# A change to a kernel

A Trainium2 kernel in Tile. Each change is traced through the code before it is run; then its result is given, and at the end why.

## The inputs

From the reference program:

~~~python
kernel_name = 'mk_adj_preln_d4_adj_64_105c52'
~~~

The reference program's inputs, by name, type and shape:

~~~text
x: float32 [3327, 64]
adj: float32 [3327, 3327]
L0_gnn_att_W: float32 [128, 1]
L0_gnn_att_b: float32 [1]
L1_gnn_weight: float32 [64, 64]
L1_gnn_bias: float32 [64]
L2_gnn_W_gat: float32 [64, 64]
L2_gnn_a_gat: float32 [128, 1]
L2_gnn_w_ih_e: float32 [192, 128]
L2_gnn_w_hh_e: float32 [192, 64]
L2_gnn_b_ih_e: float32 [192]
L2_gnn_b_hh_e: float32 [192]
L2_gnn_w_ih_n: float32 [192, 64]
L2_gnn_w_hh_n: float32 [192, 64]
L2_gnn_b_ih_n: float32 [192]
L2_gnn_b_hh_n: float32 [192]
L3_gnn_r: float32 [1]
L3_gnn_w_att: float32 [128, 1]
L3_gnn_b_att: float32 [1]
~~~

## The kernel

This version passes the check below. Parts that the changes do not touch are left out, as marked.

~~~python
import math
from contextlib import ExitStack
import concourse.bass as bass
import concourse.tile as tile
from concourse import mybir
from concourse.masks import make_identity
from concourse._compat import with_exitstack
F32 = mybir.dt.float32
BF = mybir.dt.bfloat16
F16 = mybir.dt.float16
F8 = mybir.dt.float8e4
AF = mybir.ActivationFunctionType
OP = mybir.AluOpType
AX = mybir.AxisListType
PSUM = bass.MemoryType.PSUM
N = 3327
P = 128
T = 26
NP = T * P
D = 64
BK = 416
LN2 = math.log(2.0)
MIN_NORM = 1e-15
CLIP = 1.0 - 1e-7
LN_EPS = 1e-5
G0, G1, G2, G3 = -0.3851200397, -1.4315723663, 0.0289761757, 1.8129648238
SX = 2.0 ** 14
X2_MIN = 22.0
ARTANH_CLIP = 0.5 * math.log((2.0 - 2.0 ** -23) * 2.0 ** 23)
def f16_parts(x):
    import struct
    parts = []
    for _ in range(3):
        parts.append(struct.unpack("<e", struct.pack("<e", x - sum(parts)))[0])
    return parts
@with_exitstack
def tile_gnn4(ctx: ExitStack, tc: tile.TileContext, x, adjT, att0, b0, w1, bias1, w_gat, a_gat,
              wih_e, whh_e, bih_e, bhh_e, wih_n, whh_n, bih_n, bhh_n, r3, att3, b3, out):
    nc = tc.nc
    V, G, A, PE = nc.vector, nc.gpsimd, nc.scalar, nc.tensor
    const = ctx.enter_context(tc.tile_pool(name="const", bufs=1))
# ... lines 42 to 48 stand in the diff
        t = const.tile([P, 1], F32, name=name)
        V.memset(t, value)
        return t
    one_c = column(1.0, "one_c")
    tiny_c = column(1e-19, "tiny_c")
    spare = const.tile([P, 1], F32, name="spare")
    nodes = const.tile([P, T], F32, name="nodes")
    V.memset(nodes, 1.0)
    G.affine_select(out=nodes, in_=nodes, pattern=[[-P, T]], compare_op=OP.is_gt, fill=0.0,
                    base=N, channel_multiplier=-1)
    shift_c = column(G2 - G1, "shift_c")
    X = const.tile([P, T, D], F32, name="X")
    X2 = X.rearrange("p (h t) d -> p h t d", h=2)
    dcol = const.tile([P, T], F32, name="dcol")
    with nc.allow_non_contiguous_dma(reason="the diagonal"):
        nc.scalar.dma_start(dcol, bass.AP(tensor=adjT.tensor, offset=adjT.offset,
# ... lines 65 to 71 stand in the diff
        s0 = pool.tile(list(src.shape), F32, name=name)
        rc = pool.tile(list(src.shape), F32, name=name + "_r")
        A.activation(s0, src, AF.Sqrt)
        V.reciprocal(rc, s0)
        V.tensor_mul(rc, rc, src)
        V.tensor_add(s0, s0, rc)
        V.tensor_scalar(s0, s0, 0.5, None, op0=OP.mult)
# ... lines 79 to 100 stand in the diff
            pt = psum.tile([P, 4 * P], F32, name="pt")
            for k in range(n):
                PE.transpose(pt[:rows, k * P:(k + 1) * P], src[:, t0 + k, :], ident)
            A.activation(dst[:, t0 * P:(t0 + n) * P], pt[:rows, :n * P], AF.Copy)
    def to_rows(psum, src, rows, use):
        per = 512 // rows
        for t0 in range(0, T, per):
            n = min(per, T - t0)
            pt = psum.tile([P, 512], F32, name="pt")
            for k in range(n):
                PE.transpose(pt[:, k * rows:(k + 1) * rows], src[:, (t0 + k) * P:(t0 + k + 1) * P],
                             ident[:rows, :rows])
            use(t0, n, pt[:, :n * rows].rearrange("p (t d) -> p t d", d=rows))
    def split3(pool, src, name):
        shape = list(src.shape)
        rest = pool.tile(shape, F32, name=name + "_rest")
        parts = []
        for k in range(3):
            part = pool.tile(shape, BF, name=f"{name}_{k}")
            V.tensor_copy(part, src if k == 0 else rest)
            if k < 2:
                V.tensor_sub(rest, src if k == 0 else rest, part)
            parts.append(part)
        return parts
    def drop_diagonal(a, b, c0, w):
        lo, hi = max(b * P, c0), min((b + 1) * P, c0 + w)
        if lo < hi:
            s = a[:, lo - c0:hi - c0]
            G.tensor_tensor(s, s, offdiag[:, lo - b * P:hi - b * P], op=OP.mult,
                            **({"saturate": False} if a.dtype == F8 else {}))
    def move(tp, hs, x2, m, s, q, r, min_norm2, um, maxn2, isqc):
        def dot(a, b_, name):
# ... lines 133 to 135 left out
            V.reduce_sum(o, prod, axis=AX.X)
            return o
        def axpby(a, xx, b_, yy, name):
            o = tp.tile([P, T, D], F32, name=name)
            o2 = tp.tile([P, T, D], F32, name="prod", bufs=2)
            V.tensor_mul(o, xx, wide(a))
            V.tensor_mul(o2, yy, wide(b_))
# ... lines 143 to 145 left out
        V.scalar_tensor_tensor(ca, ca, 2.0, s, op0=OP.mult, op1=OP.subtract)
        if q is not None:
            V.tensor_sub(ca, ca, q)
        bx = tp.tile([P, T], F32, name="bx")
        V.tensor_scalar(bx, x2, -1.0, 1.0, op0=OP.mult, op1=OP.add)
        vv = axpby(ca, hs, bx, m, "vv")
        f = tp.tile([P, T], F32, name="f")
        V.tensor_scalar(f, bx, MIN_NORM, None, op0=OP.max)
        th = tp.tile([P, T], F32, name="th")
        if r is None:
            V.tensor_mul(vv, vv, wide(f))
            p2 = dot(vv, vv, "p2")
            by = tp.tile([P, T], F32, name="by")
            V.tensor_scalar(by, p2, -1.0, 1.0, op0=OP.mult, op1=OP.add)
# ... lines 160 to 163 left out
            V.tensor_scalar(t, x2, min_norm2, None, op0=OP.max)
            t = sqrt_(tp, t, "ts")
# ... lines 166 to 172 left out
            V.tensor_mul(second, hs, wide(th))
            point, p2, bp = vv, p2, by
        else:
            t = dot(vv, vv, "t")
            V.tensor_scalar(t, t, 1e-8, None, op0=OP.max)
            t = sqrt_(tp, t, "ts")
# ... lines 179 to 183 left out
            V.tensor_mul(vv, vv, wide(th))
            point, second, p2, bp = hs, vv, x2, bx
        y2 = dot(second, second, "y2")
        xy = dot(point, second, "xy")
        V.tensor_scalar(xy, xy, 2.0, 1.0, op0=OP.mult, op1=OP.add)
# ... lines 189 to 192 left out
        V.tensor_add(y2, y2, xy)
        V.tensor_scalar(y2, y2, MIN_NORM, None, op0=OP.max)
        V.reciprocal(y2, y2)
        V.tensor_mul(res, res, wide(y2))
        n2 = dot(res, res, "n2")
        V.tensor_scalar(n2, n2, maxn2, None, op0=OP.max)
        n2 = sqrt_(tp, n2, "ns")
        V.reciprocal(n2, n2)
        V.tensor_scalar(n2, n2, 1.0 - 0.004, 1.0, op0=OP.mult, op1=OP.min)
        if isqc is not None:
            V.tensor_scalar(n2, n2, isqc, None, op0=OP.mult)
        V.tensor_mul(res, res, wide(n2))
        V.tensor_add(X, X, res)
    ident_bf = const.tile([P, P], BF, name="ident_bf")
    G.tensor_copy(ident_bf, ident)
    ident_h = const.tile([P, P], F16, name="ident_h")
    G.tensor_copy(ident_h, ident)
    pick = const.tile([3 * T, T], BF, name="pick")
    V.memset(pick, 1.0)
    G.affine_select(out=pick, in_=pick, pattern=[[-3, T]], compare_op=OP.is_ge, fill=0.0,
# ... lines 213 to 222 stand in the diff
        if r is None:
            for t, value in ((cc, 1.0), (sqc, 1.0), (isqc, 1.0), (um, 0.0), (maxn2, min_norm2)):
# ... lines 225 to 230 stand in the diff
            V.reciprocal(isqc, sqc)
            V.tensor_scalar(um, sqc, min_norm / MIN_NORM, None, op0=OP.mult)
            V.tensor_scalar(maxn2, cc, min_norm2, None, op0=OP.mult)
        return wlr, bcol, cc, sqc, isqc, um, maxn2
    def hyperbolic_series(r, params, ok, masks=None, done=None):
        KE = D + 9
        W = 512
        with ExitStack() as st:
            pers = st.enter_context(tc.tile_pool(name="hs", bufs=1))
            Xr = pers.tile([P, T, D], F32, name="Xr")
            X0 = pers.tile([P, T, 32], F32, name="X0")
            x2 = pers.tile([P, T], F32, name="x2")
            ia = pers.tile([P, T], F32, name="ia")
            XT = pers.tile([P, NP], F16, name="XT")
            XE = pers.tile([KE, NP], F16, name="XE")
            Xp = pers.tile([P, T, 2 * D + 9], F16, name="Xp")
            hi, lo, F = Xp[:, :, :D], Xp[:, :, D:2 * D], Xp[:, :, 2 * D:]
            LT = pers.tile([3 * T, P], BF, name="LT")
            right = pers.tile([P, T], F32, name="right")
            M = pers.tile([P, T, D], F32, name="M")
            M0, hm, mm = [pers.tile([P, T], F32, name=n) for n in ("M0", "hm", "mm")]
            root = pers.tile([P, T], F32, name="root")
            wlr, bcol, cc, sqc, isqc, um, maxn2 = params
            with tc.tile_pool(name="hsp", bufs=1) as tp, tc.tile_pool(name="hsps", bufs=2, space=PSUM) as ps:
                A.memzero(X0)
                Xe = tp.tile([P, T, KE], F16, name="Xe")
                E = Xe[:, :, D:]
                V.memset(E[:, :, 6:], SX)
                for k, part in enumerate(f16_parts((1.0 - 2.0 * G1) * SX)):
                    V.memset(F[:, :, 6 + k:7 + k], part)
                def parts3(x_, name, dtype):
                    o = tp.tile([P, T, 3], dtype, name=name)
                    lo = tp.tile([P, T], F32, name=name + "_r")
                    for k in range(3):
                        V.tensor_copy(o[:, :, k], x_ if k == 0 else lo)
                        if k < 2:
                            V.tensor_sub(lo, x_ if k == 0 else lo, o[:, :, k])
# ... lines 268 to 276 stand in the diff
                V.tensor_scalar(ax, x2, 1.0, None, op0=OP.subtract)
                V.reciprocal(ia, ax)
                ia2 = tp.tile([P, T], F32, name="ia2")
# ... lines 280 to 296 stand in the diff
                x0s = tp.tile([P, T], F32, name="x0s")
                V.tensor_scalar(x0s, x0, SX, None, op0=OP.mult)
                p0 = parts3(x0s, "p0", F16)
# ... lines 300 to 329 stand in the diff
                V.reduce_sum(ok, good, axis=AX.X)
            with tc.tile_pool(name="hsw", bufs=2) as wk, tc.tile_pool(name="hsps", bufs=2, space=PSUM) as ps, \
                    tc.tile_pool(name="hsacc", bufs=2, space=PSUM) as pa, \
                    tc.manual_schedule(engines={mybir.EngineType.Activation, mybir.EngineType.DVE,
                                                mybir.EngineType.PE, mybir.EngineType.Pool}):
                tiles = [(c0, min(W, NP - c0), b2) for c0 in range(0, NP, W) for b2 in range(T // 2)]
                K = len(tiles)
                XC, XF = {}, {}
                acc, acc0, leftB, adjs, sigs, Ls, ys, later = {}, {}, {}, {}, {}, {}, {}, {}
                def load(k):
                    c0, n, b2 = tiles[k]
                    adjs[k] = wk.tile([P, 2, W], F32, name="adj", bufs=4)[:, :, :n]
                    nc.sync.dma_start(adjs[k], adjT[2 * b2 * P:(2 * b2 + 2) * P, c0:c0 + n]
                                      .rearrange("(s p) i -> p s i", p=P))
                def columns(k):
                    c0, n, b2 = tiles[k]
                    XC[c0] = wk.tile([P, W], F16, name="XC")
                    for o in range(2):
                        nc.sync.dma_start(XC[c0][o * D:(o + 1) * D, :n], XT[:D, c0:c0 + n])
                def begin(k):
# ... lines 350 to 352 left out
                    for i in range(n // P):
                        t, cs = c0 // P + i, slice(i * P, (i + 1) * P)
                        PE.matmul(acc[c0][:, cs], pick[:, t:t + 1].to_broadcast([3 * T, P]), LT, start=True, stop=True)
                    for i in range(n // P):
                        t, cs = c0 // P + i, slice(i * P, (i + 1) * P)
                        PE.matmul(acc0[c0][:KE, cs], Xp[:, t, D:], ident_h, start=True, stop=True)
                def begin2(k):
# ... lines 360 to 362 left out
                    XF[c0] = wk.tile([KE, W], F16, name="XF")
                    A.activation(XF[c0][:, :n], acc0[c0][:KE, :n], AF.Copy)
                    if masks is None:
                        t0, nt = c0 // P, n // P
                        G.tensor_tensor(diag[:, c0:c0 + n].rearrange("p (t i) -> p t i", i=P),
                                        ident[:, None, :].to_broadcast([P, nt, P]),
                                        dcol[:, t0:t0 + nt, None].to_broadcast([P, nt, P]), op=OP.mult)
                def sigmoid(k):
                    c0, n, b2 = tiles[k]
                    sig = sigs[k] = wk.tile([P, 2, W], F32, name="sig", bufs=6)[:, :, :n]
                    for s in range(2):
                        A.activation(sig[:, s, :], leftB[c0][:, :n], AF.Sigmoid,
                                     bias=right[:, 2 * b2 + s:2 * b2 + s + 1])
                    if masks is None:
# ... lines 377 to 381 left out
                    G.tensor_tensor(sig, adj, sig, op=OP.mult)
                def products(k):
                    c0, n, b2 = tiles[k]
                    L = Ls[k] = ps.tile([P, 2, W], F32, name="L")[:, :, :n]
                    for s in range(2):
                        rows = slice((2 * b2 + s) * P, (2 * b2 + s + 1) * P)
                        PE.matmul(L[:, s, :], XT[:, rows], XC[c0][:, :n], start=True, stop=False)
                        PE.matmul(L[:, s, :], XE[:, rows], XF[c0][:, :n], start=False, stop=True)
                def square(k):
                    c0, n, b2 = tiles[k]
                    ys[k] = wk.tile([P, 2, W], F32, name="y")[:, :, :n]
                    A.activation(ys[k], Ls[k], AF.Square, scale=-0.5 / SX ** 2, bias=shift_c)
                def weights(k):
                    L, y, sig = Ls.pop(k), ys.pop(k), sigs[k]
                    V.scalar_tensor_tensor(L, y, G3, L, op0=OP.add, op1=OP.mult)
                    V.tensor_mul(sig, L, sig)
                def sums(k):
                    c0, n, b2 = tiles[k]
                    last = b2 == T // 2 - 1
                    for s in range(2):
                        PE.matmul(acc[c0][s * D:(s + 1) * D, :n], Xr[:, 2 * b2 + s, :], sigs[k][:, s, :],
# ... lines 403 to 413 left out
                def out_of(k, c0, n):
                    a = wk.tile([P, 2, W], F32, name="sum")
                    A.activation(a[:, 0, :n], acc[c0][:, :n], AF.Copy)
                    A.activation(a[:, 1, :n], acc0[c0][:, :n], AF.Copy)
                    later[k + 6] = lambda: back(k, c0, n, a)
                def back(k, c0, n, a):
                    for i in range(n // P):
                        cs = slice(i * P, (i + 1) * P)
                        PE.transpose(acc[c0][:, cs], a[:, 0, cs], ident)
                        PE.transpose(acc0[c0][:, cs], a[:, 1, cs], ident)
                    later[k + 7] = lambda: to_m(k, c0, n)
                def to_m(k, c0, n):
                    ts, nt = slice(c0 // P, (c0 + n) // P), n // P
# ... lines 427 to 429 left out
                    V.tensor_add(M[:, ts, :], pm[:, :, 1, :], a[:, :nt, :])
                    V.reduce_sum(M0[:, ts], acc0[c0][:, :n].rearrange("p (t q d) -> p t q d", q=4, d=32)[:, :, :, 0],
                                 axis=AX.X)
                    later[k + 8] = lambda: dot(k, ts, Xr, hm)
                def dot(k, ts, of, to):
                    prod = wk.tile([P, 4, D], F32, name="half")[:, :ts.stop - ts.start, :]
                    V.tensor_mul(prod, of[:, ts, :], M[:, ts, :])
                    V.reduce_sum(to[:, ts], prod, axis=AX.X)
                    if to is hm:
                        later[k + 9] = lambda: dot(k, ts, M, mm)
                if masks is None:
# ... lines 441 to 443 left out
                for k in range(-5, K + 10):
# ... lines 445 to 450 left out
                    if 0 <= k + 2 < K:
                        if masks is None and k + 5 < K:
                            load(k + 5)
                        sigmoid(k + 2)
                    if 0 <= k < K:
                        weights(k)
# ... lines 457 to 464 left out
            with tc.tile_pool(name="hse", bufs=1) as tp:
# ... lines 466 to 472 left out
                V.tensor_scalar(k1, ia, -0.25 * G0 / SX ** 2, None, op0=OP.mult)
                V.tensor_scalar(hm, hm, -0.125 * G0 / SX ** 2, None, op0=OP.mult)
# ... lines 475 to 480 left out
                V.tensor_scalar(bx, x2, -1.0, 1.0, op0=OP.mult, op1=OP.add)
                cx, bh = mul("cx", ca, x2), mul("bh", bx, hm)
# ... lines 483 to 492 left out
                if r is None:
# ... lines 494 to 497 left out
                    V.tensor_scalar(by, p2, -1.0, 1.0, op0=OP.mult, op1=OP.add)
                    V.tensor_scalar(g, by, MIN_NORM, None, op0=OP.max)
                    V.reciprocal(g, g)
                    V.tensor_mul(t, root, g)
# ... lines 502 to 506 left out
                    V.tensor_mul(y2, y2, x2)
                    V.scalar_tensor_tensor(vh, vh, f, th, op0=OP.mult, op1=OP.mult)
                else:
                    V.tensor_scalar(t, v2, 1e-8, None, op0=OP.max)
                    t = sqrt_(tp, t, "ts")
# ... lines 512 to 518 left out
                    p2 = x2
                V.tensor_scalar(vh, vh, 2.0, 1.0, op0=OP.mult, op1=OP.add)
# ... lines 521 to 527 left out
                if r is None:
# ... lines 529 to 540 left out
                n2 = mul("n2", ah, x2)
# ... lines 542 to 548 left out
                n2 = sqrt_(tp, n2, "ns")
                V.reciprocal(n2, n2)
                V.tensor_scalar(n2, n2, 1.0 - 0.004, 1.0, op0=OP.mult, op1=OP.min)
                V.tensor_scalar(n2, n2, isqc, None, op0=OP.mult)
# ... lines 553 to 557 left out
                parts = [slice(0, T)] if done is None else [slice(0, T // 2), slice(T // 2, T)]
                for ts in parts:
                    n = ts.stop - ts.start
                    for a, b in ((Xr, ah), (M, am)):
                        prod = tp.tile([P, n, D], F32, name="prod", bufs=2)
                        V.tensor_mul(prod, a[:, ts, :], b[:, ts, None].to_broadcast([P, n, D]))
                        V.tensor_add(X[:, ts, :], X[:, ts, :], prod)
                    if done is not None:
                        done(ts)
    def hyperbolic(att, b_att, r, min_norm, min_norm2):
        W = 2 * BK
        with ExitStack() as st:
            pers = st.enter_context(tc.tile_pool(name="hy", bufs=1))
            rows = pers.tile([P, T, D + 2], F32, name="rows")
# ... lines 572 to 576 left out
            right = pers.tile([P, T], F32, name="right")
# ... lines 578 to 582 left out
            isqc = None
            hs = rows[:, :, :D]
            x2 = rows[:, :, D]
            with tc.tile_pool(name="hyp", bufs=1) as tp, tc.tile_pool(name="hyps", bufs=2, space=PSUM) as ps:
                w_l = tp.tile([D, 1], F32, name="w_l")
                w_r = tp.tile([D, 1], F32, name="w_r")
                nc.sync.dma_start(w_l, att[:D])
                nc.sync.dma_start(w_r, att[D:])
                bcol = tp.tile([P, 1], F32, name="bcol")
                nc.scalar.dma_start(bcol, bcast_rows(b_att))
                w_lb = tp.tile([D, P], F32, name="w_lb")
                V.tensor_copy(w_lb, w_l.to_broadcast([D, P]))
                H = tp.tile([P, T, D], F32, name="H")
                norm_relu(tp, H)
                sq = tp.tile([P, T, D], F32, name="sq")
                V.tensor_mul(sq, H, H)
                V.reduce_sum(x2, sq, axis=AX.X)
                V.memset(floor, 1e-7)
                V.memset(maxn2, min_norm2)
                if r is None:
                    V.memset(um, min_norm)
                    V.memset(lns, 1.0)
                    V.memset(lnb, 0.0)
                    V.tensor_copy(hs, H)
                else:
                    cc = tp.tile([P, 1], F32, name="cc")
                    nc.scalar.dma_start(cc, bcast_rows(r))
                    V.tensor_mul(cc, cc, cc)
                    V.reciprocal(cc, cc)
                    sqc = sqrt_(tp, cc, "sqc")
                    isqc = pers.tile([P, 1], F32, name="isqc")
                    V.reciprocal(isqc, sqc)
                    V.tensor_scalar(um, sqc, min_norm, None, op0=OP.mult)
                    V.tensor_mul(lns, cc, sqc)
# ... lines 617 to 620 left out
                    V.tensor_scalar(maxn2, cc, min_norm2, None, op0=OP.mult)
                    V.tensor_max(floor, floor, maxn2)
                    V.tensor_scalar(hs, H, sqc, None, op0=OP.mult)
                    V.tensor_scalar(x2, x2, cc, None, op0=OP.mult)
                V.memset(rows[:, :, D + 1:], 1.0)
# ... lines 626 to 628 left out
                V.tensor_copy(rows2[:, :, D + 1], x2)
                z = tp.tile([P, T], F32, name="z")
                V.tensor_scalar(z, x2, floor, None, op0=OP.max)
                z = sqrt_(tp, z, "zs")
# ... lines 633 to 637 left out
                V.tensor_scalar(v, zc, -1.0, 1.0, op0=OP.mult, op1=OP.add)
                A.activation(lu, zc, AF.Ln, bias=one_c)
                A.activation(lv, v, AF.Ln)
                V.scalar_tensor_tensor(v, zc, 1.0, v, op0=OP.add, op1=OP.subtract)
                V.scalar_tensor_tensor(v, zc, 2.0, v, op0=OP.mult, op1=OP.subtract)
# ... lines 643 to 647 left out
                V.tensor_mul(xt, H, wide(z))
                to_columns(ps, LdT, rows, D + 2)
# ... lines 650 to 663 left out
                V.tensor_scalar(right, pr, bcol, None, op0=OP.add)
            with tc.tile_pool(name="hyadj", bufs=3) as ap, tc.tile_pool(name="hyw", bufs=2) as wk, \
                    tc.tile_pool(name="hyps", bufs=3, space=PSUM) as ps, \
                    tc.tile_pool(name="hyacc", bufs=1, space=PSUM) as pa, \
                    tc.manual_schedule(engines={mybir.EngineType.Activation}):
                for c in range(NP // W):
                    c0 = c * W
                    acc = [pa.tile([D + 2, BK], F32, name=f"acc{h}") for h in range(2)]
                    for b2 in range(T // 2):
# ... lines 673 to 676 left out
                        for s in range(2):
                            b = 2 * b2 + s
                            drop_diagonal(adj[:, s, :], b, c0, W)
                            A.activation(sig[:, s, :], leftB[:, c0:c0 + W], AF.Sigmoid,
                                         bias=right[:, b:b + 1])
                        A.preload_act_table_set("natural_log_exp_and_others")
                        G.tensor_tensor(adj, adj, sig, op=OP.mult)
                        pair = []
                        for s in range(2):
# ... lines 686 to 688 left out
                            for h in range(2):
                                cs = slice(c0 + h * BK, c0 + (h + 1) * BK)
                                hc = slice(h * BK, (h + 1) * BK)
# ... lines 692 to 699 left out
                            G.tensor_tensor(p, dm, df, op=OP.mult)
                            y = wk.tile([P, W], F32, name="y")
                            A.activation(y, p, AF.Ln, bias=tiny_c, scale=lns)
                            A.activation(y, y, AF.Exp, bias=lnb, scale=-0.5)
                            q = wk.tile([P, W], F32, name="q")
                            A.activation(q, y, AF.Square)
                            G.tensor_tensor(q, q, p, op=OP.mult)
                            V.scalar_tensor_tensor(y, q, 3.0, y, op0=OP.subtract, op1=OP.mult)
# ... lines 708 to 711 left out
                            V.tensor_scalar(v, z, -1.0, 1.0, op0=OP.mult, op1=OP.add)
                            pair.append((y, z, v))
                        A.preload_act_table_set("natural_log")
                        for s, (y, z, v) in enumerate(pair):
# ... lines 716 to 720 left out
                            V.scalar_tensor_tensor(v, z, 1.0, v, op0=OP.add, op1=OP.subtract)
                            V.scalar_tensor_tensor(v, z, 2.0, v, op0=OP.mult, op1=OP.subtract)
                            G.tensor_tensor(lu, lu, lv, op=OP.subtract)
                            G.tensor_tensor(lu, lu, v, op=OP.add)
# ... lines 725 to 732 left out
            with tc.tile_pool(name="hye", bufs=1) as tp, tc.tile_pool(name="hyps", bufs=2, space=PSUM) as ps:
# ... lines 734 to 737 left out
    def decay_sum():
        W = 4 * BK
        K = 128.0
        with ExitStack() as st:
            pers = st.enter_context(tc.tile_pool(name="dc", bufs=1))
            outT = pers.tile([D, NP], F32, name="outT")
            after = pers.tile([P, P], BF, name="after")
# ... lines 745 to 748 left out
            with tc.tile_pool(name="dcp", bufs=1) as tp, tc.tile_pool(name="dcps", bufs=2, space=PSUM) as ps:
# ... lines 750 to 756 left out
                H = tp.tile([P, T, D], F32, name="H")
# ... lines 758 to 769 left out
            with tc.tile_pool(name="dcadj", bufs=4) as ap, tc.tile_pool(name="dcw", bufs=3) as wk, \
                    tc.tile_pool(name="dcps", bufs=2, space=PSUM) as ps, \
                    tc.tile_pool(name="dcacc", bufs=1, space=PSUM) as pa:
# ... lines 773 to 805 left out
            with tc.tile_pool(name="dcps", bufs=2, space=PSUM) as ps:
                to_rows(ps, outT, D, lambda t0, n, src: V.tensor_add(
                    X[:, t0:t0 + n, :], X[:, t0:t0 + n, :], src))
    def signed_gat():
        W = 2 * BK
        with ExitStack() as st:
            pers = st.enter_context(tc.tile_pool(name="gt", bufs=1))
            H = pers.tile([P, T, D], F32, name="H")
# ... lines 814 to 831 left out
            V.tensor_copy(a12[:, :D], acol[:, 0:1].to_broadcast([P, D]))
            V.tensor_copy(a12[:, D:], acol[:, 1:2].to_broadcast([P, D]))
            V.tensor_copy(swap[:, :D], ident[:, D:])
            V.tensor_copy(swap[:, D:], ident[:, :D])
# ... lines 836 to 849 left out
            with tc.tile_pool(name="gtp", bufs=1) as tp, tc.tile_pool(name="gtps", bufs=2, space=PSUM) as ps:
                norm_relu(tp, H)
                to_columns(ps, hT, H, D)
                parts = split3(pers, H, "h3")
            with tc.tile_pool(name="gtadj", bufs=3) as ap, tc.tile_pool(name="gtw", bufs=3) as wk, \
                    tc.tile_pool(name="gtacc", bufs=1, space=PSUM) as pa:
                for c in range(NP // W):
# ... lines 857 to 859 left out
                    for b in range(T):
# ... lines 861 to 864 left out
                        for k, (op, sign) in enumerate(((OP.is_gt, 1.0), (OP.is_lt, -1.0))):
                            mk = wk.tile([P, W], BF, name=f"mask{k}")
# ... lines 867 to 869 left out
                            A.activation(vl, adj, AF.Relu, scale=sign)
                            values.append(vl)
                        for h in range(2):
                            cs = slice(h * BK, (h + 1) * BK)
                            first, last = b == 0, b == T - 1
                            for k in range(2):
                                o = slice(k * D, (k + 1) * D)
# ... lines 877 to 880 left out
                                PE.matmul(pv[h][o, :], H[:, b, :], values[k][:, cs], start=first, stop=last)
                    for h in range(2):
                        cs = slice(c0 + h * BK, c0 + (h + 1) * BK)
                        A.activation(ns[:, cs], pn[h], AF.Copy)
                        V.tensor_copy(cnt[:, cs], pc[h])
                        A.activation(val[:, cs], pv[h], AF.Copy)
            esT = pers.tile([D, NP], F32, name="esT")
            oT = pers.tile([D, NP], F32, name="oT")
            with tc.tile_pool(name="gte", bufs=2) as tp, tc.tile_pool(name="gtps", bufs=1, space=PSUM) as ps:
                for k in range(NP // BK):
                    cs = slice(k * BK, (k + 1) * BK)
                    def mm(lhsT, rhs, name, rows_=P):
# ... lines 893 to 895 left out
                        A.activation(t, o, AF.Copy)
# ... lines 897 to 921 left out
                    A.activation(esT[:, cs], po, AF.Copy)
            with tc.tile_pool(name="gte", bufs=2) as tp, tc.tile_pool(name="gtps", bufs=2, space=PSUM) as ps:
                for k in range(NP // BK):
                    cs = slice(k * BK, (k + 1) * BK)
                    outs = []
                    for g, xin in (("e", ns[:, cs]), ("n", esT[:, cs])):
# ... lines 928 to 930 left out
                        for i, nm in enumerate(("pr", "pz")):
# ... lines 932 to 935 left out
                            A.activation(sg, pg, AF.Sigmoid, bias=brz[:, i:i + 1])
# ... lines 937 to 942 left out
                        V.scalar_tensor_tensor(nn, ph, bht[:, 2:3], gate[0], op0=OP.add, op1=OP.mult)
# ... lines 944 to 951 left out
            with tc.tile_pool(name="gte", bufs=2) as tp, tc.tile_pool(name="gtps", bufs=2, space=PSUM) as ps:
                def use(t0, n, src):
                    o = tp.tile([P, 8, D], F32, name="o")
                    V.tensor_mul(o[:, :n, :], src, dcol[:, t0:t0 + n, None].to_broadcast([P, n, D]))
                    V.tensor_add(X[:, t0:t0 + n, :], X[:, t0:t0 + n, :], o[:, :n, :])
                to_rows(ps, oT, D, use)
    def to_pairs(psum, dst, src):
        for t0 in range(0, T // 2, 4):
            n = min(4, T // 2 - t0)
            pt = psum.tile([P, 4 * P], F32, name="pt")
            for k in range(n):
                t = t0 + k
                PE.transpose(pt[:, k * P:(k + 1) * P], src[:, t, :, :].rearrange("p o d -> p (o d)"), ident)
            A.activation(dst[:, t0 * P:(t0 + n) * P], pt[:, :n * P], AF.Copy)
    def from_pairs(psum, src, use, w=None, base=None):
        for t0 in range(0, T // 2, 4):
            n = min(4, T // 2 - t0)
            pt = psum.tile([P, 4, 2, D], F32, name="pt")
            if base is not None:
                PE.matmul(pt[:, :n, :, :], base[0], base[1][:, :2 * n, :], start=True, stop=True)
            for k in range(n):
                cs = slice((t0 + k) * P, (t0 + k + 1) * P)
                if w is None:
                    PE.transpose(pt[:, k, :, :], src[:, cs], ident)
                else:
                    PE.matmul(pt[:, k, :, :], src[:, cs], w, start=base is None, stop=True,
                              skip_group_check=True)
            use(t0, n, pt[:, :n, :, :].rearrange("p t h d -> p h t d"))
# ... lines 980 to 985 left out
        V.scalar_tensor_tensor(same, adj, 1.0, adj, op0=OP.is_equal, op1=OP.is_equal, accum_out=count)
    def gru_weights(pool):
        wg = pool.tile([P, P], F32, name="wg")
        G.memset(wg, 0.0)
# ... lines 990 to 992 left out
        for wi, wh, bi, bh in ((wih_e, whh_e, bih_e, bhh_e), (wih_n, whh_n, bih_n, bhh_n)):
            g = len(gru)
            wt = pool.tile([P, 6, P], F32, name=f"gw{g}")
            G.memset(wt, 0.0)
            bt = pool.tile([P, 6], F32, name=f"gb{g}")
            brz = pool.tile([P, 3], F32, name=f"gs{g}")
            for o in (0, D):
                q = slice(o, o + D)
# ... lines 1001 to 1004 left out
            G.tensor_tensor(brz, bt[:, :3], bt[:, 3:], op=OP.add)
            gru.append((wt, bt, brz))
        return wg, gru
    def plain_decay(masks, zo, deg):
        K = 200.0
        steps = [(c, b) for c in range(2) for b in range(T - 1, -1, -1)]
        with ExitStack() as st:
# ... lines 1012 to 1014 left out
            after = pers.tile([P, P], BF, name="after")
            rest = pers.tile([P, P], BF, name="rest")
# ... lines 1017 to 1019 left out
            G.memset(wt, 0.0)
# ... lines 1021 to 1023 left out
            nc.scalar.dma_start(bias, bass.AP(tensor=bias1.tensor, offset=bias1.offset, ap=[[0, 1], [0, 8], [1, D]]))
# ... lines 1025 to 1032 left out
            with tc.tile_pool(name="pdc", bufs=1) as tp:
                tri = tp.tile([P, P], F32, name="tri")
                V.memset(tri, 1.0)
                G.affine_select(out=tri, in_=tri, pattern=[[-1, P]], compare_op=OP.is_gt, fill=0.0,
                                base=0, channel_multiplier=1)
                V.scalar_tensor_tensor(after, ident, -K, tri, op0=OP.mult, op1=OP.add)
                V.tensor_scalar(rest, after, -1.0, 1.0, op0=OP.mult, op1=OP.add)
            with tc.tile_pool(name="pdacc", bufs=1, space=PSUM) as pa, tc.manual_schedule(
# ... lines 1041 to 1049 left out
                def make_mask(k):
# ... lines 1051 to 1054 left out
                    if k not in LATE:
                        same = wk.tile([P, 2, CW], BF, name="same", bufs=1)
                        zeros_and_ones(same, adj, zo[:, k:k + 1])
                def counts(k, o, w):
                    for h in range(2):
                        PE.matmul(cnt[o][:, h, :BK], w, cols(k, o, h), start=w is after and steps[k][1] == T - 1,
                                  stop=True, skip_group_check=True)
                def weights(k, o):
                    if o == 0:
                        ws[k] = wk.tile([P, 2, 2, BK], BF, name="w")
                    A.activation(ws[k][:, o, :, :], cnt[o][:, :, :BK], AF.Exp, scale=-LN2, bias=ebias)
# ... lines 1066 to 1076 left out
                def degrees(c, o):
                    q = slice(o * D, (o + 1) * D)
                    A.activation(deg[q, c * CW:(c + 1) * CW].rearrange("p (h i) -> p h i", h=2),
                                 cnt[o][q, :, :BK], AF.Copy)
                def out_of(c):
                    for h in range(2):
                        A.activation(outP[:, c * CW + h * BK:c * CW + (h + 1) * BK], acc[h], AF.Copy)
# ... lines 1084 to 1086 left out
                with tc.tile_pool(name="pdp", bufs=1) as tp:
                    H = tp.tile([P, T, D], F32, name="H")
                    norm_relu(tp, H)
                    table_of(AF.Exp)
                    parts = split3(pers, H, "h3")
                for o in range(2):
                    cnt[o] = pa.tile([P, 2, 512], F32, name=f"cnt{o}")
                for k in range(K_ + 2):
                    c, b = steps[min(max(k, 0), K_ - 1)]
                    if 0 <= k < K_:
                        counts(k, 0, after)
                        weights(k, 0)
# ... lines 1099 to 1102 left out
                    if 0 <= k < K_:
                        counts(k, 1, after)
                        weights(k, 1)
# ... lines 1106 to 1120 left out
                table_of(AF.Sqrt)
            with tc.tile_pool(name="pdps", bufs=2, space=PSUM) as ps:
                from_pairs(ps, outP, lambda t0, n, src: V.tensor_add(
                    X2[:, :, t0:t0 + n, :], X2[:, :, t0:t0 + n, :], src), wt, (ones, bias))
    def plain_gat(masks, zo, deg, wg, gru):
# ... lines 1126 to 1128 left out
        with ExitStack() as st:
            pers = st.enter_context(tc.tile_pool(name="pg", bufs=1))
            H = pers.tile([P, T // 2, 2, D], F32, name="H")
# ... lines 1132 to 1134 left out
            with tc.tile_pool(name="pgp", bufs=1) as tp, tc.tile_pool(name="pgps", bufs=2, space=PSUM) as ps:
                norm_relu(tp, tp.tile([P, T, D], F32, name="hn"), H.rearrange("p k o d -> p o k d"))
                to_pairs(ps, hP, H)
                parts = split3(pers, H, "h3")
            with tc.tile_pool(name="pgacc", bufs=1, space=PSUM) as pa, tc.tile_pool(name="pgl", bufs=2) as wk:
# ... lines 1140 to 1149 left out
                for b in range(T - 1, -1, -1):
                    mask = masks[b // 2][:, b % 2, :]
                    for i, w in enumerate([p[:, b % C2, b // C2, :] for p in parts]):
# ... lines 1153 to 1157 left out
                    if b == T - 4:
                        few = wk.tile([P, HP], BF, name="few", bufs=1)
                        V.tensor_scalar(few, deg, 100.0, None, op0=OP.is_le)
                        V.reduce_sum(zo[:, 2 * T:2 * T + 1], few, axis=AX.X)
                        for k in range(C):
                            cs = slice(k * BK, (k + 1) * BK)
                            V.tensor_sub(deg[:, cs], deg[:, cs], dg[k])
                            V.tensor_scalar(deg[:, cs], deg[:, cs], 1.0, None, op0=OP.max)
                            V.reciprocal(deg[:, cs], deg[:, cs])
                    if b % 2 == 0:
                        same = wk.tile([P, 2, CW], BF, name="same", bufs=1)
                        k = LATE[(T - 1 - b) // 2]
                        zeros_and_ones(same, late.pop(0), zo[:, k:k + 1])
                for k in range(C):
                    A.activation(xs[0][:, k * BK:(k + 1) * BK], acc[k], AF.Copy)
            with tc.tile_pool(name="pge", bufs=2) as tp, tc.tile_pool(name="pgps", bufs=2, space=PSUM) as ps:
                for k in range(C):
                    cs = slice(k * BK, (k + 1) * BK)
                    V.tensor_mul(deg[:, cs], deg[:, cs], xs[0][:, cs])
                    pe = ps.tile([P, BK], F32, name="pr")
                    PE.matmul(pe, wg, deg[:, cs], start=True, stop=True)
                    A.activation(xs[1][:, cs], pe, AF.Copy)
                for g in range(2):
                    wt, bt, brz = gru[g]
                    for k in range(C):
                        cs = slice(k * BK, (k + 1) * BK)
                        x_, h_ = xs[g][:, cs], hP[:, cs]
                        gate = []
                        for i, nm in enumerate(("pr", "pz")):
# ... lines 1187 to 1190 left out
                            A.activation(sg, pg, AF.Sigmoid, bias=brz[:, i:i + 1])
# ... lines 1192 to 1197 left out
                        V.scalar_tensor_tensor(nn, ph, bt[:, 5:6], gate[0], op0=OP.add, op1=OP.mult)
                        V.tensor_add(nn, nn, pi)
                        A.activation(nn, nn, AF.Tanh, bias=bt[:, 2:3])
                        o = tp.tile([P, BK], F32, name="o")
                        V.tensor_sub(o, h_, nn)
                        V.tensor_mul(o, o, gate[1])
                        if g == 0:
                            V.tensor_add(oP[:, cs], o, nn)
                        else:
                            V.tensor_add(nn, nn, oP[:, cs])
                            V.tensor_add(oP[:, cs], o, nn)
            with tc.tile_pool(name="pge", bufs=2) as tp, tc.tile_pool(name="pgps", bufs=2, space=PSUM) as ps:
                d2 = dcol.rearrange("p (h t) -> p h t", h=2)
                def use(t0, n, src):
                    o = tp.tile([P, 2, 4, D], F32, name="o")
                    V.tensor_mul(o[:, :, :n, :], src, d2[:, :, t0:t0 + n, None].to_broadcast([P, 2, n, D]))
                    V.tensor_add(X2[:, :, t0:t0 + n, :], X2[:, :, t0:t0 + n, :], o[:, :, :n, :])
                from_pairs(ps, oP, use)
    def load():
        nc.sync.dma_start(X, x.rearrange("p (t d) -> p t d", d=D))
    def store(ts=slice(0, T)):
        nc.sync.dma_start(out.rearrange("p (t d) -> p t d", d=D)[:, ts, :], X[:, ts, :])
    ok = const.tile([P, 3], F32, name="ok")
# ... lines 1221 to 1227 stand in the diff
            zo = pool.tile([P, 2 * T + 1], F32, name="zo")
            deg = pool.tile([P, NP // 2], F32, name="deg")
# ... lines 1230 to 1235 stand in the diff
    bad = const.tile([1, 1], F32, name="bad")
    badi = const.tile([1, 1], mybir.dt.int32, name="badi")
    with tc.tile_pool(name="okps", bufs=1, space=PSUM) as ps:
        po = ps.tile([1, 3], F32, name="po")
        PE.matmul(po, one_c, ok, start=True, stop=True)
        V.reduce_sum(bad, po, axis=AX.X)
    V.tensor_scalar(bad, bad, 2.0 * N + P, None, op0=OP.not_equal)
    V.tensor_copy(badi, bad)
    with tc.If(nc.values_load(badi, min_val=0, max_val=1,
                              skip_runtime_bounds_check_because="the outcome of a comparison") > 0):
        load()
        hyperbolic(att0, b0, None, 1e-15, 1e-30)
        decay_sum()
        signed_gat()
        hyperbolic(att3, b3, r3, math.sqrt(1e-15), 1e-15)
        store()
def kernel(x, adj, L0_gnn_att_W, L0_gnn_att_b, L1_gnn_weight, L1_gnn_bias, L2_gnn_W_gat, L2_gnn_a_gat,
           L2_gnn_w_ih_e, L2_gnn_w_hh_e, L2_gnn_b_ih_e, L2_gnn_b_hh_e, L2_gnn_w_ih_n, L2_gnn_w_hh_n,
           L2_gnn_b_ih_n, L2_gnn_b_hh_n, L3_gnn_r, L3_gnn_w_att, L3_gnn_b_att):
    import numpy as np
# ... lines 1256 to 1274 left out
    for i, a in enumerate(given):
        a = np.ascontiguousarray(a)
        arrays[f"in_{i}"] = a
        args.append(nc.dram_tensor(f"in_{i}", a.shape, mybir.dt.from_np(a.dtype), kind="ExternalInput").ap())
# ... lines 1279 to 1283 left out
~~~

## The check

Each version is built for the chip and then run in the instruction-level simulator with its race detector on. The run must end, and the outputs must be finite and agree with the reference within bounds. A version can fail by a data race, a semaphore race, a deadlock, NaN or inf, wrong values, a read of memory that it has not written, or a refusal by the build. The simulator fills memory that was never written with NaN and refuses most reads of bytes that still belong to an earlier tile. Tile gives a tile its slot at its first write; tiles of one tag take their slots in the order in which the code first writes them, while other ready work may be reordered; a deadlock over slots is found when the kernel is built. The race detector takes semaphore waits and drains, with what follows from them, as order. Queue order serves between TensorE's matmuls and transposes, except in the row-tile case below; on another engine it does not order a compute instruction's write after an earlier compute instruction's read, whatever the distance. It also counts as data races, when nothing orders them, two engines on one PSUM bank and 32-partition quadrant, reads included; two matmuls from different row tiles of one tiling mode into one bank and quadrant; and two Pool instructions in which different Q7 cores both read or both write the same 16 partitions, the cores being counted from each operand's start partition. A wait on an engine's compute instruction covers its earlier compute instructions. Most reads of SBUF or PSUM bytes last written under another tensor's name are refused, padding included.

## Change 1, to the kernel above

~~~diff
--- before.py
+++ after.py
@@ -42,7 +42,7 @@
     ident = const.tile([P, P], F32, name="ident")
     make_identity(nc, ident)
     offdiag = const.tile([P, P], F32, name="offdiag")
-    V.tensor_scalar(offdiag, ident, -1.0, 1.0, op0=OP.mult, op1=OP.add)
+    G.tensor_scalar(offdiag, ident, -1.0, 1.0, op0=OP.mult, op1=OP.add)
     ones_bf = const.tile([P, P], BF, name="ones_bf")
     V.memset(ones_bf, 1.0)
     def column(value, name):
@@ -65,7 +65,7 @@
                                           ap=[[NP + 1, P], [P * (NP + 1), T], [1, 1]]))
     diag = const.tile([P, NP], BF, name="diag")
     def wide(t, n=D):
-        return t[:, :, None].to_broadcast([P, T, n])
+        return t[:, :, None].to_broadcast([P, t.shape[1], n])
     def bcast_rows(dram, n=1):
         return bass.AP(tensor=dram.tensor, offset=dram.offset, ap=[[0, P], [1, n]])
     def sqrt_(pool, src, name):
@@ -79,22 +79,25 @@
         return s0
     def table_of(f, after=None):
         A.activation(spare, one_c if after is None else after, f)
+    HALVES = slice(0, T // 2), slice(T // 2, T)
     def norm_relu(pool, h, dst=None):
         s = pool.tile([P, T], F32, name="ln_s")
-        V.reduce_sum(s, X, axis=AX.X)
+        v = pool.tile([P, T], F32, name="ln_v")
+        sq = pool.tile([P, T, D], F32, name="ln_sq")
+        for ts in HALVES:
+            V.reduce_sum(s[:, ts], X[:, ts, :], axis=AX.X)
         V.tensor_scalar(s, s, 1.0 / D, None, op0=OP.mult)
-        V.tensor_sub(h, X, wide(s))
-        sq = pool.tile([P, T, D], F32, name="ln_sq")
-        V.tensor_mul(sq, h, h)
-        v = pool.tile([P, T], F32, name="ln_v")
-        V.reduce_sum(v, sq, axis=AX.X)
+        for ts in HALVES:
+            V.tensor_sub(h[:, ts, :], X[:, ts, :], wide(s[:, ts]))
+            A.activation(sq[:, ts, :], h[:, ts, :], AF.Square)
+        for ts in HALVES:
+            V.reduce_sum(v[:, ts], sq[:, ts, :], axis=AX.X)
         V.tensor_scalar(v, v, 1.0 / D, LN_EPS, op0=OP.mult, op1=OP.add)
         sd = sqrt_(pool, v, "ln_sd")
         V.reciprocal(sd, sd)
-        V.tensor_mul(h, h, wide(sd))
-        if dst is not None:
-            h = h.rearrange("p (o k) d -> p o k d", o=2)
-        V.tensor_scalar(h if dst is None else dst, h, 0.0, None, op0=OP.max)
+        for o, ts in enumerate(HALVES):
+            V.scalar_tensor_tensor(h[:, ts, :] if dst is None else dst[:, o], h[:, ts, :], 0.0, wide(sd[:, ts]),
+                                   op0=OP.max, op1=OP.mult)
     def to_columns(psum, dst, src, rows, post=None):
         for t0 in range(0, T, 4):
             n = min(4, T - t0)
@@ -213,10 +216,18 @@
                     base=0, channel_multiplier=1)
     G.affine_select(out=pick, in_=pick, pattern=[[3, T]], compare_op=OP.is_ge, fill=0.0,
                     base=2, channel_multiplier=-1)
-    def ball(att, b_att, r, min_norm, min_norm2):
+    def ball(att, b_att, r, min_norm, min_norm2, after=None):
         k = "0" if r is None else "1"
-        wlr = const.tile([P, 2, D], F32, name="wlr" + k)
-        nc.scalar.dma_start(wlr, bcast_rows(att, 2 * D).rearrange("p (k d) -> p k d", k=2))
+        wc = const.tile([P, 2], F32, name="wc" + k)
+        with nc.allow_non_contiguous_dma(reason="128 weights"):
+            for o in range(2):
+                nc.scalar.dma_start(wc[o * D:(o + 1) * D, :],
+                                    bass.AP(tensor=att.tensor, offset=att.offset, ap=[[1, D], [D, 2], [1, 1]]))
+        wlr = const.tile([P, 2, 3], BF, name="wlr" + k)
+        for i in range(3):
+            G.tensor_copy(wlr[:, :, i], wc)
+            if i < 2:
+                G.tensor_tensor(wc, wc, wlr[:, :, i], op=OP.subtract)
         bcol = const.tile([P, 1], F32, name="bcol" + k)
         nc.scalar.dma_start(bcol, bcast_rows(b_att))
         cc, sqc, isqc, um, maxn2 = [const.tile([P, 1], F32, name=n + k) for n in ("cc", "sqc", "isqc", "um", "maxn")]
@@ -225,6 +236,7 @@
                 V.memset(t, value)
         else:
             nc.scalar.dma_start(cc, bcast_rows(r))
+            V.scalar_tensor_tensor(cc, after, -3e38, cc, op0=OP.min, op1=OP.max)
             V.tensor_mul(cc, cc, cc)
             V.reciprocal(cc, cc)
             V.tensor_copy(sqc, sqrt_(const, cc, "sq"))
@@ -268,9 +280,11 @@
                     return o
                 H = tp.tile([P, T, D], F32, name="H")
                 norm_relu(tp, H)
-                sq = tp.tile([P, T, D], F32, name="ln_sq")
-                V.tensor_mul(sq, H, H)
-                V.reduce_sum(x2, sq, axis=AX.X)
+                sq = tp.tile([P, T, D], F32, name="sq")
+                for ts in HALVES:
+                    A.activation(sq[:, ts, :], H[:, ts, :], AF.Square)
+                for ts in HALVES:
+                    V.reduce_sum(x2[:, ts], sq[:, ts, :], axis=AX.X)
                 if r is not None:
                     V.tensor_scalar(x2, x2, cc, None, op0=OP.mult)
                 ax = tp.tile([P, T], F32, name="ax")
@@ -280,17 +294,28 @@
                 V.tensor_scalar(ia2, ia, 2.0, None, op0=OP.mult)
                 if r is not None:
                     V.tensor_scalar(ia2, ia2, sqc, None, op0=OP.mult)
-                V.tensor_mul(Xr, H, wide(ia2))
-                A.activation(hi, Xr, AF.Copy, scale=SX)
-                V.scalar_tensor_tensor(lo, Xr, SX, hi, op0=OP.mult, op1=OP.subtract)
-                def to_columns16(dst, src, rows):
+                for ts in HALVES:
+                    V.tensor_mul(Xr[:, ts, :], H[:, ts, :], wide(ia2[:, ts]))
+                    A.activation(hi[:, ts, :], Xr[:, ts, :], AF.Copy, scale=SX)
+                V.tensor_scalar(root, x2, 1.0, None, op0=OP.max)
+                root_ = sqrt_(tp, root, "zs")
+                for ts in HALVES:
+                    V.scalar_tensor_tensor(lo[:, ts, :], Xr[:, ts, :], SX, hi[:, ts, :], op0=OP.mult, op1=OP.subtract)
+                def to_columns16(dst, src, rows, odd):
                     for t0 in range(0, T, 4):
                         n = min(4, T - t0)
-                        pt = ps.tile([P, 4 * P], F16, name="pt")
+                        pt = ps.tile([P, 4 * P], F16, name="pt", bufs=4)
                         for k in range(n):
                             PE.transpose(pt[:rows, k * P:(k + 1) * P], src[:, t0 + k, :], ident_h)
-                        A.activation(dst[:, t0 * P:(t0 + n) * P], pt[:rows, :n * P], AF.Copy)
-                to_columns16(XT, Xp[:, :, :2 * D], P)
+                        if t0 // 4 % 2 == odd:
+                            V.tensor_copy(dst[:, t0 * P:(t0 + n) * P], pt[:rows, :n * P])
+                        else:
+                            A.activation(dst[:, t0 * P:(t0 + n) * P], pt[:rows, :n * P], AF.Copy)
+                to_columns16(XT, Xp[:, :, :2 * D], P, 1)
+                pw = ps.tile([P, 512], F32, name="pw", bufs=1)
+                for t in range(T):
+                    PE.matmul(pw[:, t * 6:(t + 1) * 6], XT[:, t * P:(t + 1) * P], wlr.rearrange("p k i -> p (k i)"),
+                              start=True, stop=True)
                 A.activation(Xe[:, :, :D], Xr, AF.Copy, scale=SX)
                 x0 = tp.tile([P, T], F32, name="x0")
                 V.scalar_tensor_tensor(x0, x2, 1.0, ia, op0=OP.add, op1=OP.mult)
@@ -300,30 +325,25 @@
                 h0, hm0, m0, l0 = p0[:, :, 0:1], p0[:, :, 0:2], p0[:, :, 1:2], p0[:, :, 2:3]
                 for k, src in ((0, h0.to_broadcast([P, T, 3])), (3, m0.to_broadcast([P, T, 2])), (5, l0)):
                     V.tensor_copy(E[:, :, k:k + src.shape[-1]], src)
-                to_columns16(XE, Xe, KE)
-                V.tensor_scalar(root, x2, 1.0, None, op0=OP.max)
-                root_ = sqrt_(tp, root, "zs")
                 V.tensor_copy(root, root_)
-                table_of(AF.Sigmoid, root[:, :1])
                 z = tp.tile([P, T], F32, name="z")
                 V.reciprocal(z, root)
                 V.tensor_mul(z, z, ax)
-                V.tensor_scalar(z, z, 0.5 * ARTANH_CLIP, isqc, op0=OP.mult, op1=OP.mult)
-                def attention(k, o):
-                    sq = tp.tile([P, T, D], F32, name="ln_sq")
-                    V.tensor_mul(sq, Xr, wlr[:, k, None, :].to_broadcast([P, T, D]))
-                    V.reduce_sum(o, sq, axis=AX.X)
-                    V.tensor_mul(o, o, z)
+                V.tensor_scalar(z, z, 0.5 * ARTANH_CLIP / SX, isqc, op0=OP.mult, op1=OP.mult)
+                lr = tp.tile([P, T, 2], F32, name="lr")
+                V.reduce_sum(lr, pw[:, :6 * T].rearrange("p (t k i) -> p t k i", k=2, i=3), axis=AX.X)
                 left = tp.tile([P, T], F32, name="left")
-                attention(0, left)
+                V.tensor_mul(left, lr[:, :, 0], z)
                 pl = parts3(left, "pl", BF)
-                pe = ps.tile([P, 4 * P], F32, name="pe")
+                table_of(AF.Sigmoid, root[:, :1])
+                pe = ps.tile([P, 4 * P], F32, name="pe", bufs=1)
                 PE.matmul(pe[:3 * T, :P], pl.rearrange("p t k -> p (t k)"), ident_bf, start=True, stop=True)
                 A.activation(LT, pe[:3 * T, :P], AF.Copy)
-                attention(1, right)
+                V.tensor_mul(right, lr[:, :, 1], z)
                 V.tensor_scalar(right, right, bcol, None, op0=OP.add)
                 for k, src in ((0, p0), (3, hm0), (5, h0)):
                     V.tensor_scalar(F[:, :, k:k + src.shape[-1]], src, -1.0, None, op0=OP.mult)
+                to_columns16(XE, Xe, KE, 0)
                 V.tensor_copy(X0[:, :, 0], x0)
                 good = tp.tile([P, T], F32, name="good")
                 V.scalar_tensor_tensor(good, x2, X2_MIN, nodes, op0=OP.is_ge, op1=OP.mult)
@@ -1221,7 +1241,6 @@
     load()
     params = ball(att0, b0, None, 1e-15, 1e-30)
     hyperbolic_series(None, params, ok[:, 0:1])
-    params = ball(att3, b3, r3, math.sqrt(1e-15), 1e-15)
     with tc.tile_pool(name="masks", bufs=1) as mp:
         masks = [mp.tile([P, 2, NP], F8, name=f"mask{k}") for k in range(T // 2)]
         with tc.tile_pool(name="middle", bufs=1) as pool:
@@ -1230,6 +1249,7 @@
             weights = gru_weights(pool)
             plain_decay(masks, zo, deg)
             plain_gat(masks, zo, deg, *weights)
+            params = ball(att3, b3, r3, math.sqrt(1e-15), 1e-15, zo[:, 2 * T:])
             V.reduce_sum(ok[:, 1:2], zo, axis=AX.X)
             V.tensor_scalar(ok[:, 1:2], ok[:, 1:2], float(T * NP + NP // 2), None, op0=OP.is_equal)
         hyperbolic_series(r3, params, ok[:, 2:3], masks, store)
~~~

### Trace

1. The diff, hunk by hunk.
- `offdiag` is computed by `G.tensor_scalar` instead of the Vector engine.
- `wide` broadcasts over `t.shape[1]` instead of `T`.
- `norm_relu` works on `HALVES` (0:13, 13:26), squares on ScalarE, and fuses relu with the scale. Its tags stay `ln_s`, `ln_v`, `ln_sq`, `ln_sd`.
- `ball` replaces the row-broadcast `wlr` with `wc` [P,2] F32 and `wlr` [P,2,3] BF. It gains `after`, which feeds `cc`.
- `hyperbolic_series` has a new tag `sq`; `Xr`, `hi` and `lo` are done by halves; `root` is computed earlier.
- `to_columns16` takes `odd`, and `pt` has `bufs=4`. New PSUM tile `pw`, new tile `lr`; `pe` has `bufs=1`. `to_columns16(XE, ...)` comes later.
- The second `ball` moves to after `plain_gat`, with `zo[:, 2 * T:]`.

2. `G.tensor_scalar(offdiag, ident, ...)`. Both operands are SBUF F32 [128,128] from partition 0, so Pool may touch them and core k serves the same 16 partitions on both sides. `drop_diagonal` reads it later on Pool under the same name. Dependencies on the tile are generated automatically, so nothing is left open.

3. `wide(s[:, ts])`: `t.shape[1]` is 13 and the result is [128,13,64], equal to `X[:, ts, :]`. For whole tiles it is still 26, so untouched callers such as `wide(th)` keep their shape.

4. `norm_relu`, first half. `s[:, 0:13]` and then `s[:, 13:26]` are reduced before the scaling of all of `s`. `h` halves are written, ScalarE writes `sq` halves, and `v` halves read them. Every column of `s`, `v` and `sq` has a writer before its reader.
Does the fused form change values? The old code did max(h*sd, 0). The new one is `op0=OP.max, op1=OP.mult`, max(h,0)*sd. `sd` is the reciprocal of a root of at least LN_EPS, hence positive, and the two agree.

5. The `dst` branch. `dst` is `H.rearrange("p k o d -> p o k d")`, so `dst[:, o]` is [128,13,64], and `h[:, ts, :]` for o=0 is t=0..12. The old code split `h` as "p (o k) d" with o=2, the same half. Without `dst`, the output equals in0 elementwise on the same addresses, and in1 is a separate tile. In `plain_decay` the call sits inside a manual schedule whose engine list is not printed. The added Squares stand in program order after their inputs and before their readers, so a fixed ScalarE order makes no cycle.

6. `ball` weights. `wc[o*D:(o+1)*D, :]` is [64,2] and the source is `[[1, D], [D, 2], [1, 1]]`: partition d, column k gets att[k*64+d]. The trailing [1,1] against a two-dimensional tile is the form `dcol` uses. The two DMAs (o=0,1) cover partitions 0–63 and 64–127, so all of `wc` is written.
Splitting: i=0 copies to bf16, the subtract leaves the rest in `wc`, i=1 likewise, i=2 takes the last part. All three columns of `wlr` are written. The Pool operands all start at partition 0, so no core crosses into another core's partitions. The rewrite of `wc` between reads is a tracked dependency.

7. `V.scalar_tensor_tensor(cc, after, -3e38, cc, op0=OP.min, op1=OP.max)`. -3e38 is within fp32. With a finite `after`, min gives -3e38 and max returns `cc` unchanged. Could `after` be unwritten? `zo[:, 2T:2T+1]` is written by `V.reduce_sum(zo[:, 2 * T:2 * T + 1], few, ...)` at b == 22 in `plain_gat`, on all 128 partitions, and `ball` is now called after that. The read falls while pool `middle` is open, so the bytes are still `zo`'s.

8. Late `const` tiles while `masks` and `middle` are open. Does a pool opened first accept new tags then? `split3(pers, H, "h3")` inside `pdp` does exactly this with an outer pool, and `bad` is added to `const` at the end. The set of `const` tags shrinks in bytes (two 512 B tiles become 8 B and 12 B ones), so the space peak of the main loop does not rise.

9. SBUF in `hsp`: the new `sq` adds 26*64*4 = 6656 B. At the second call, masks are 13*2*3328 = 86528 B, the `hs` pool about 38 KiB, `hsp` about 27 KiB, and const perhaps 20 KiB. That is about 170 KiB, below the roughly 208 KiB the Trainium skill's SBUF page calls usable.

10. PSUM in `hsps`: `pt` is 4 banks, `pw` 1, `pe` 1, six of eight. `pt` trips for XT are t0=0,4,...,24: seven tiles, the last with n=2. Chunks 1, 3, 5 are evacuated by Vector and 0, 2, 4, 6 by ScalarE. Tile 4 waits for one of the four slots, whose reader depends only on its transposes; no circular wait appears. Vector may read F16 from PSUM. Each transpose writes 128 columns of 2-byte elements at an even, aligned start, so pairs are whole words.

11. `pw`: for t=0, columns 0:6; t=13, 78:84; t=25, 150:156. All lie in one 2 KiB bank.
`start=True` clears the bank's bits each time. Does that lose earlier columns? By the skill's PSUM page only bits are cleared, not data, and no column is accumulated onto again. The reduce reads `pw[:, :156]`, all written. The full 128-row contraction uses one row tile, and Vector reads after the tracked writes.
Operands: `XT[:, t*P:(t+1)*P]` F16 [128,128] and `wlr` BF [128,6]. Is the mix legal? The skill does not state a ban on fp16 with bf16, and `counts` already pairs a bf16 `after` with the F8 masks. This remains a small doubt.

12. Values. XT rows 0–63 are hi and 64–127 lo, both times the duplicated weights, so the product is SX·Xr·w summed over three weight parts. `ARTANH_CLIP / SX` in `z` removes the factor. Column order k*3+i matches "p (t k i)". `lr[:, :, 0]` feeds `left` and `lr[:, :, 1]` feeds `right`, as `attention(0)` and `attention(1)` did. About 22 bits of Xr survive, ample for a sigmoid argument.

13. Moved lines. `root` is written from the scaled `x2`, `root_` stays in `zs`, and the copy precedes `V.reciprocal(z, root)` and `table_of`. `to_columns16(XE, Xe, KE, 0)` follows all writes of `E` and `Xe[:, :, :D]`. The 73 rows written in `pt` are the 73 read. `F` writes touch Xp columns 128 on, away from the transposed 0:128. The removed `attention` leaves no printed use of the old `wlr` shape; the omitted lines cannot be checked.

14. No printed line yields a failure. The riskiest new access is the fp16-by-bf16 matmul into `pw` with repeated `start=True`; disjoint columns `t * 6:(t + 1) * 6` close the accumulation question, and only the dtype mix keeps some doubt. Next is the late `ball` reading `zo`, closed by the reduce at `b == T - 4`. The version is expected to pass.

Verdict before the run: it passes the check (chance of passing: 84 in 100).

### Result

The version passed the check. It also gave the right result on a Trainium2 chip.

## Why change 1 passed

A near version produced NaN or inf:

~~~text
NonfiniteError: cc1_5139 has 9 nonfinite elements, 7.03125%
~~~

From that version to this one:

~~~diff
--- before.py
+++ after.py
@@ -237,5 +237,5 @@
         else:
             nc.scalar.dma_start(cc, bcast_rows(r))
-            V.scalar_tensor_tensor(cc, after, 0.0, cc, op0=OP.is_gt, op1=OP.mult)
+            V.scalar_tensor_tensor(cc, after, -3e38, cc, op0=OP.min, op1=OP.max)
             V.tensor_mul(cc, cc, cc)
             V.reciprocal(cc, cc)
@@ -1250,5 +1250,5 @@
             plain_decay(masks, zo, deg)
             plain_gat(masks, zo, deg, *weights)
-            params = ball(att3, b3, r3, math.sqrt(1e-15), 1e-15, deg[:, :1])
+            params = ball(att3, b3, r3, math.sqrt(1e-15), 1e-15, zo[:, 2 * T:])
             V.reduce_sum(ok[:, 1:2], zo, axis=AX.X)
             V.tensor_scalar(ok[:, 1:2], ok[:, 1:2], float(T * NP + NP // 2), None, op0=OP.is_equal)
~~~

The easiest place to break is the late `ball`, which passes a live tile through `cc` only to order it after a write inside `plain_gat`. `V.scalar_tensor_tensor(cc, after, -3e38, cc, op0=OP.min, op1=OP.max)` keeps it right: any finite `after` above -3e38 gives -3e38, and the max returns `cc` unchanged.

The near version computed `(after > 0.0) * cc` with `deg[:, :1]`. By then `deg` is no longer a clamped reciprocal degree: `V.tensor_mul(deg[:, cs], deg[:, cs], xs[0][:, cs])` has overwritten it with a product of aggregated features. Where that product is not above 0, `cc` becomes 0, `V.tensor_mul(cc, cc, cc)` keeps 0, and `V.reciprocal(cc, cc)` gives inf.

The message names a `cc1` tile with 9 nonfinite elements at 7.03125%, which is 9 of 128: some partitions only, as a data-dependent comparison would leave. The 9 entries are likely exact zeros from rectified features; their values are not printed.

The new operand `zo[:, 2 * T:]` is a written count, and its value no longer matters. The rule, from the code: an operand used only for order must not change the result for any value it can hold.

The trace in hindsight. Step 7 places the reduce into `zo[:, 2 * T:2 * T + 1]` in `plain_gat`, as the code has it; that call also precedes the moved `ball`, so the conclusion holds. Step 7 decided it: the min with -3e38 and the max with `cc` make the value of `after` irrelevant, and `zo[:, 2 * T:2 * T + 1]` is written at b == 22, before the moved `ball`. Recounting gives 6656 B for `sq`, 86528 B for the masks, six PSUM banks and 156 columns in `pw`, as stated.

The doubt in step 11 about fp16 against bf16 operands is settled: the build accepted it and the chip gave the right result. Its support from `counts` rested on the left-out definition of `cols`. Step 5 left the manual schedule's engine list open, also unprinted; the pass shows no deadlock there. The space figures of step 9 were partly estimates.

To carry over. When a tile is passed into an instruction only to force order, check that the arithmetic returns the other operand unchanged for every value the tile holds at that point, after any in-place reuse such as that of `deg`.
